# Expert loop: both FFN biases kept resident in SBUF and indexed by the expert number on ScalarE and VectorE, replacing per-tile bias loads

A Trainium2 kernel in raw Bass, reviewed for correctness before it was run.

## The reference

~~~python
import numpy as np
import jax
import jax.numpy as jnp
def _softmax(x, axis=-1):
    return jax.nn.softmax(x, axis=axis)
def _gelu(x):
    return jax.nn.gelu(x, approximate=True)
def _silu(x):
    return jax.nn.silu(x)
def _sigmoid(x):
    return jax.nn.sigmoid(x)
def _layernorm(x, axis=-1, eps=1e-5):
    m = jnp.mean(x, axis=axis, keepdims=True)
    v = jnp.var(x, axis=axis, keepdims=True)
    return (x - m) / jnp.sqrt(v + eps)
def _scatter_add(tgt, idx, src, axis=0):
    return tgt.at[idx].add(src)
def _segment_sum(src, seg, n):
    return jax.ops.segment_sum(src, seg, n)
kernel_name = 'mk_conv_attn_hybrid_d2_conv_nchw256_a6ef21'
def setup_inputs(seed: int = 0):
    np.random.seed(seed)
    _w = jnp.asarray
    def _rec_inputs():
        import jax
        import jax.numpy as jnp
        _gk = jax.random.key(seed)
        x = -0.0002928 + 1 * jax.random.normal(jax.random.fold_in(_gk, 1), (4, 256, 64, 64), jnp.float32)
        return x
    x = _rec_inputs()
    def _L0_conv_setup():
        import jax, jax.numpy as jnp
        import numpy as np
        K_SIZE = 3
        PAD = K_SIZE // 2
        EPS = 1e-05
        def _forward(x, Wq, bq, Wk, bk, Wv, bv, Wo, bo):
            B, C, H, W = x.shape
            mean = jnp.mean(x, axis=(2, 3), keepdims=True)
            var = jnp.var(x, axis=(2, 3), keepdims=True)
            xn = (x - mean) * jax.lax.rsqrt(var + EPS)
            p = jnp.pad(xn, ((0, 0), (0, 0), (PAD, PAD), (PAD, PAD)))
            p = jnp.transpose(p, (0, 2, 3, 1))
            xc = jnp.transpose(xn, (0, 2, 3, 1))
            scale = jnp.asarray(C, x.dtype) ** (-0.5)
            q = (xc @ Wq + bq) * scale
            kf = p @ Wk + bk
            vf = p @ Wv + bv
            Kw = jnp.stack([kf[:, dh:dh + H, dw:dw + W, :] for dh in range(K_SIZE) for dw in range(K_SIZE)], axis=3)
            Vw = jnp.stack([vf[:, dh:dh + H, dw:dw + W, :] for dh in range(K_SIZE) for dw in range(K_SIZE)], axis=3)
            logits = jnp.einsum('bhwc,bhwnc->bhwn', q, Kw)
            attn = jax.nn.softmax(logits, axis=-1)
            ctx = jnp.einsum('bhwn,bhwnc->bhwc', attn, Vw)
            out = ctx @ Wo + bo
            return jnp.transpose(out, (0, 3, 1, 2))
        key = jax.random.key(seed)
        ks = jax.random.split(key, 9)
        B, C, H, W = (4, 256, 64, 64)
        Cout = 256
        sc = 1.0 / np.sqrt(C)
        return {'x': jax.random.normal(ks[0], (B, C, H, W), dtype=jnp.float32), 'Wq': jax.random.normal(ks[1], (C, C), dtype=jnp.float32) * sc, 'bq': jax.random.normal(ks[2], (C,), dtype=jnp.float32) * 0.02, 'Wk': jax.random.normal(ks[3], (C, C), dtype=jnp.float32) * sc, 'bk': jax.random.normal(ks[4], (C,), dtype=jnp.float32) * 0.02, 'Wv': jax.random.normal(ks[5], (C, C), dtype=jnp.float32) * sc, 'bv': jax.random.normal(ks[6], (C,), dtype=jnp.float32) * 0.02, 'Wo': jax.random.normal(ks[7], (C, Cout), dtype=jnp.float32) * sc, 'bo': jax.random.normal(ks[8], (Cout,), dtype=jnp.float32) * 0.02}
    _L0_conv_all = _L0_conv_setup()
    _L0_conv_in = {k: v for k, v in _L0_conv_all.items() if k in ('Wq', 'bq', 'Wk', 'bk', 'Wv', 'bv', 'Wo', 'bo', )}
    del _L0_conv_all
    def _L1_attn_setup():
        import jax, jax.numpy as jnp
        import numpy as np
        ATTWSIZE = 64
        def _windowed_sum(v, w):
            cs = jnp.cumsum(v, axis=1)
            T = v.shape[1]
            shifted = jnp.pad(cs, ((0, 0), (w, 0), (0, 0)))[:, :T, :]
            return cs - shifted
        key = jax.random.key(seed)
        k1, k2, k3 = jax.random.split(key, 3)
        B, T, D, A = (32, 4096, 256, 128)
        x = jax.random.normal(k1, (B, T, D), dtype=jnp.float32)
        Wp = jax.random.normal(k2, (A, D), dtype=jnp.float32) / np.sqrt(D).astype(np.float32)
        bp = jnp.zeros((A,), dtype=jnp.float32)
        Wg = jax.random.normal(k3, (1, A), dtype=jnp.float32) / np.sqrt(A).astype(np.float32)
        return {'x': x, 'Wp': Wp, 'bp': bp, 'Wg': Wg}
    _L1_attn_all = _L1_attn_setup()
    _L1_attn_in = {k: v for k, v in _L1_attn_all.items() if k in ('Wp', 'bp', 'Wg', )}
    del _L1_attn_all
    def _L1_ffn_setup():
        import jax, jax.numpy as jnp
        import numpy as np
        NUM_EXPERTS = 8
        TOP_K = 2
        B, S, D = (8, 8192, 256)
        def _moe(tokens, router_w, w1, b1, w2, b2):
            N = tokens.shape[0]
            E = router_w.shape[0]
            logits = tokens.astype(jnp.float32) @ router_w.astype(jnp.float32).T
            probs = jax.nn.softmax(logits, axis=-1)
            rw, re = jax.lax.top_k(probs, TOP_K)
            if TOP_K > 1:
                rw = rw / jnp.maximum(rw.sum(-1, keepdims=True), 1e-12)
            rw = rw.astype(tokens.dtype)
            combine = jnp.zeros((N, E), tokens.dtype).at[jnp.arange(N)[:, None], re].set(rw)
            out = tokens
            for e in range(E):
                h = jax.nn.gelu(tokens @ w1[e] + b1[e], approximate=False)
                y = h @ w2[e] + b2[e]
                out = out + combine[:, e:e + 1] * y
            return out
        key = jax.random.key(seed)
        ks = jax.random.split(key, 4)
        scale = 1.0 / np.sqrt(D).astype(np.float32)
        return {'input_embeddings': jax.random.normal(ks[0], (B, S, D), jnp.float32), 'router_w': jax.random.normal(ks[1], (NUM_EXPERTS, D), jnp.float32) * scale, 'w1': jax.random.normal(ks[2], (NUM_EXPERTS, D, D), jnp.float32) * scale, 'b1': jnp.zeros((NUM_EXPERTS, D), jnp.float32), 'w2': jax.random.normal(ks[3], (NUM_EXPERTS, D, D), jnp.float32) * scale, 'b2': jnp.zeros((NUM_EXPERTS, D), jnp.float32)}
    _L1_ffn_all = _L1_ffn_setup()
    _L1_ffn_in = {k: v for k, v in _L1_ffn_all.items() if k in ('router_w', 'w1', 'b1', 'w2', 'b2', )}
    del _L1_ffn_all
    return {
        "x": x,
        "L0_conv_Wq": _L0_conv_in["Wq"],
        "L0_conv_bq": _L0_conv_in["bq"],
        "L0_conv_Wk": _L0_conv_in["Wk"],
        "L0_conv_bk": _L0_conv_in["bk"],
        "L0_conv_Wv": _L0_conv_in["Wv"],
        "L0_conv_bv": _L0_conv_in["bv"],
        "L0_conv_Wo": _L0_conv_in["Wo"],
        "L0_conv_bo": _L0_conv_in["bo"],
        "L1_attn_Wp": _L1_attn_in["Wp"],
        "L1_attn_bp": _L1_attn_in["bp"],
        "L1_attn_Wg": _L1_attn_in["Wg"],
        "L1_ffn_router_w": _L1_ffn_in["router_w"],
        "L1_ffn_w1": _L1_ffn_in["w1"],
        "L1_ffn_b1": _L1_ffn_in["b1"],
        "L1_ffn_w2": _L1_ffn_in["w2"],
        "L1_ffn_b2": _L1_ffn_in["b2"],
    }
def reference(x, L0_conv_Wq, L0_conv_bq, L0_conv_Wk, L0_conv_bk, L0_conv_Wv, L0_conv_bv, L0_conv_Wo, L0_conv_bo, L1_attn_Wp, L1_attn_bp, L1_attn_Wg, L1_ffn_router_w, L1_ffn_w1, L1_ffn_b1, L1_ffn_w2, L1_ffn_b2):
    import jax
    import jax.numpy as jnp
    def _L0_conv_ref(x, Wq, bq, Wk, bk, Wv, bv, Wo, bo):
        import jax, jax.numpy as jnp
        import numpy as np
        K_SIZE = 3
        PAD = K_SIZE // 2
        EPS = 1e-05
        def _forward(x, Wq, bq, Wk, bk, Wv, bv, Wo, bo):
            B, C, H, W = x.shape
            mean = jnp.mean(x, axis=(2, 3), keepdims=True)
            var = jnp.var(x, axis=(2, 3), keepdims=True)
            xn = (x - mean) * jax.lax.rsqrt(var + EPS)
            p = jnp.pad(xn, ((0, 0), (0, 0), (PAD, PAD), (PAD, PAD)))
            p = jnp.transpose(p, (0, 2, 3, 1))
            xc = jnp.transpose(xn, (0, 2, 3, 1))
            scale = jnp.asarray(C, x.dtype) ** (-0.5)
            q = (xc @ Wq + bq) * scale
            kf = p @ Wk + bk
            vf = p @ Wv + bv
            Kw = jnp.stack([kf[:, dh:dh + H, dw:dw + W, :] for dh in range(K_SIZE) for dw in range(K_SIZE)], axis=3)
            Vw = jnp.stack([vf[:, dh:dh + H, dw:dw + W, :] for dh in range(K_SIZE) for dw in range(K_SIZE)], axis=3)
            logits = jnp.einsum('bhwc,bhwnc->bhwn', q, Kw)
            attn = jax.nn.softmax(logits, axis=-1)
            ctx = jnp.einsum('bhwn,bhwnc->bhwc', attn, Vw)
            out = ctx @ Wo + bo
            return jnp.transpose(out, (0, 3, 1, 2))
        return _forward(x, Wq, bq, Wk, bk, Wv, bv, Wo, bo)
    def _L1_attn_ref(x, Wp, bp, Wg):
        import jax, jax.numpy as jnp
        import numpy as np
        ATTWSIZE = 64
        def _windowed_sum(v, w):
            cs = jnp.cumsum(v, axis=1)
            T = v.shape[1]
            shifted = jnp.pad(cs, ((0, 0), (w, 0), (0, 0)))[:, :T, :]
            return cs - shifted
        proj = jnp.tanh(jnp.einsum('btd,ad->bta', x, Wp) + bp)
        g = jax.nn.sigmoid(jnp.einsum('bta,oa->bto', proj, Wg))
        wx = g * x
        num = _windowed_sum(wx, ATTWSIZE)
        den = _windowed_sum(g, ATTWSIZE)
        return num / den
    def _L1_ffn_ref(input_embeddings, router_w, w1, b1, w2, b2):
        import jax, jax.numpy as jnp
        import numpy as np
        NUM_EXPERTS = 8
        TOP_K = 2
        B, S, D = (8, 8192, 256)
        def _moe(tokens, router_w, w1, b1, w2, b2):
            N = tokens.shape[0]
            E = router_w.shape[0]
            logits = tokens.astype(jnp.float32) @ router_w.astype(jnp.float32).T
            probs = jax.nn.softmax(logits, axis=-1)
            rw, re = jax.lax.top_k(probs, TOP_K)
            if TOP_K > 1:
                rw = rw / jnp.maximum(rw.sum(-1, keepdims=True), 1e-12)
            rw = rw.astype(tokens.dtype)
            combine = jnp.zeros((N, E), tokens.dtype).at[jnp.arange(N)[:, None], re].set(rw)
            out = tokens
            for e in range(E):
                h = jax.nn.gelu(tokens @ w1[e] + b1[e], approximate=False)
                y = h @ w2[e] + b2[e]
                out = out + combine[:, e:e + 1] * y
            return out
        b, s, d = input_embeddings.shape
        tokens = input_embeddings.reshape(b * s, d)
        return _moe(tokens, router_w, w1, b1, w2, b2).reshape(b, s, d)
    def _gn(v, G=32, eps=1e-5):
        B_, C_, H_, W_ = v.shape
        g = v.reshape(B_, G, C_ // G, H_, W_)
        m = jnp.mean(g, axis=(2, 3, 4), keepdims=True)
        s = jnp.var(g, axis=(2, 3, 4), keepdims=True)
        return ((g - m) / jnp.sqrt(s + eps)).reshape(v.shape)
    def _ln_c(v, eps=1e-6):
        m = jnp.mean(v, axis=1, keepdims=True)
        s = jnp.var(v, axis=1, keepdims=True)
        return (v - m) / jnp.sqrt(s + eps)
    def _ln_t(v, eps=1e-5):
        m = jnp.mean(v, axis=-1, keepdims=True)
        s = jnp.var(v, axis=-1, keepdims=True)
        return (v - m) / jnp.sqrt(s + eps)
    def _to_tokens(v):
        B_, C_, H_, W_ = v.shape
        return v.reshape(B_, C_, H_ * W_).transpose(0, 2, 1)
    def _from_tokens(t, like):
        B_, C_, H_, W_ = like.shape
        return t.transpose(0, 2, 1).reshape(B_, C_, H_, W_)
    x = x + _L0_conv_ref(_gn(x), L0_conv_Wq, L0_conv_bq, L0_conv_Wk, L0_conv_bk, L0_conv_Wv, L0_conv_bv, L0_conv_Wo, L0_conv_bo)
    t = _to_tokens(x)
    t = t + _L1_attn_ref(_ln_t(t), L1_attn_Wp, L1_attn_bp, L1_attn_Wg)
    t = t + _L1_ffn_ref(_ln_t(t), L1_ffn_router_w, L1_ffn_w1, L1_ffn_b1, L1_ffn_w2, L1_ffn_b2)
    x = _from_tokens(t, x)
    return x
_drawn_inputs = setup_inputs
def setup_inputs(seed=0):
    import zlib
    import numpy as np
    out = dict(_drawn_inputs(seed))
    spreads = {'L1_attn_bp': (0.0, 2.0), 'L1_ffn_b1': (0.0, 0.333), 'L1_ffn_b2': (0.0, 0.1)}
    factors = {'L0_conv_bq': 4.208, 'L0_conv_bk': 64.0}
    for name, (base, spread) in spreads.items():
        noise = np.random.default_rng([zlib.crc32(name.encode()), seed]).standard_normal(out[name].shape)
        drawn = base * np.exp(spread * noise) if base else spread * noise
        out[name] = jnp.asarray(drawn.astype(out[name].dtype))
    for name, factor in factors.items():
        out[name] = (out[name] * factor).astype(out[name].dtype)
    return out
~~~

## The kernel before

This version passed the check below.

Parts that the change does not touch are left out, as marked.

~~~python
import concourse.bass as bass
from concourse import mybir
from contextlib import ExitStack
LAG = {"N": -2, "A": -1, "V": -1, "B": 0, "C": 1, "D": 2, "E": 3, "S": 3}
EVERY = {}
def stage_runs(stage, at, blocks):
    return 0 <= at < blocks and at % EVERY.get(stage, 1) == 0
def stage_count(stage, at, blocks):
    return -(-min(max(at, 0), blocks) // EVERY.get(stage, 1))
class Iteration:
    def __init__(self, base, off, blocks):
        self.base, self.off, self.blocks = base, off, blocks
    def runs(self, stage):
        if self.base is not None:
            return True
        return stage_runs(stage, self.off - LAG[stage], self.blocks)
    def block(self, stage):
        at = self.off - LAG[stage]
        return at if self.base is None else self.base * 2 + at
    def pair(self, stage, back=0):
        at = (self.off - LAG[stage] - back) // 2
        return at if self.base is None else self.base + at
# ... lines 23 to 55 left out
def hybrid(nc, x, wqT, wkT, wvT, wo, bq, bk, bv, bo, wpT, bp, wg, rwT, w1, b1, w2, b2, out):
# ... lines 57 to 61 left out
    ALU = mybir.AluOpType
    ACT = mybir.ActivationFunctionType
    AX = mybir.AxisListType
    P = 128
    NI, C, H, W = x.shape
    CC = C // P
    HW = H * W
    NT = NI * HW
    ROWS = 8
    BT = ROWS * W
    KT = BT // P
    IB = H // ROWS
    NB = NI * IB
    PW = W + 2
    NBR = 4 * PW
    REAL = 4 * W
    VC = KT + 1
    EVERY["V"] = IB
    A = wpT.shape[1]
    E = rwT.shape[1]
    WIN = 64
    SCALE = float(C) ** -0.5
    EPS, TOKEN_EPS = 1e-5, 1e-5
    FAR = 1e30
    CAP = NT + BT
    NJ = 2 * NT // BT + E - 1
    SPARE = NJ - 2 * NT // BT
    ROOM = E * CAP + SPARE * BT
# ... lines 90 to 92 left out
    with ctx:
        def sb(name, shape, dt=f32):
            return ctx.enter_context(nc.sbuf_tensor(name, shape, dt))
        def sem(name):
            return ctx.enter_context(nc.semaphore(name))
        def sig(name, order):
            return Signal(sem(name), order)
        CR = C + 6
        sent = nc.dram_tensor("sent", [ROOM, CR], f32).ap()
        blanks = nc.dram_tensor("blanks", [E * BT, CR], f32).ap()
        answers = nc.dram_tensor("answers", [2 * NT + 2 * (E + SPARE) * BT, C], f32).ap()
# ... lines 104 to 133 left out
        XROWS = 3
# ... lines 135 to 140 left out
        m_bank = [ctx.enter_context(nc.psum_tensor(f"m_bank{i}", [P, 512], f32)) for i in range(4)]
        s_bank = [ctx.enter_context(nc.psum_tensor(f"s_bank{i}", [P, 512], f32)) for i in range(2)]
        t_bank = ctx.enter_context(nc.psum_tensor("t_bank", [P, 512], f32))
        o_bank = ctx.enter_context(nc.psum_tensor("o_bank", [P, 512], f32))
        last_blocks = ExitStack()
        def kb(name, shape, dt=f32):
            return last_blocks.enter_context(nc.sbuf_tensor(name, shape, dt))
        WHOLE = 2 * (NB - 2) - (E - 1)
        REST = NJ - WHOLE
# ... lines 150 to 180 left out
        def tb(name, shape, dt=f32):
            return tokens_only.enter_context(nc.sbuf_tensor(name, shape, dt))
# ... lines 183 to 189 left out
        def pb(name, shape, dt=f32):
            return prep.enter_context(nc.sbuf_tensor(name, shape, dt))
# ... lines 192 to 206 left out
        XR = 8
# ... lines 208 to 230 left out
        AHEAD = 14
        EARLY = AHEAD - IB - 2
# ... lines 233 to 420 left out
        def prologue_vector(eng):
# ... lines 422 to 424 left out
            eng.wait_ge(w_in, 16 * 12)
            eng.tensor_copy(bqb[:, :, :], bq_s[:, :, :].broadcast_to([P, CC, P])).then_inc(dve_const, 1)
            eng.wait_ge(pool_const, 23)
            eng.tensor_copy(band_cur[:, :], cur_s[:, :])
# ... lines 429 to 453 left out
        def lb(name, shape, dt=f32):
            return loop1.enter_context(nc.sbuf_tensor(name, shape, dt))
# ... lines 456 to 458 left out
        SEEN = [(img, blk) for img in range(1, NI) for blk in range(IB) if seen_at(img, blk) >= -2]
# ... lines 460 to 469 left out
        TT = 3
# ... lines 471 to 498 left out
        JOBS = ("VV0 AV1 AR0 Epos BX01 AR1 Dtr01 Dtr23 Ctr01 Ctr23 Drouter Cproj AV2 Cgate BX23 AV4 Cwin0 AV3 "
# ... lines 500 to 569 left out
        def blank_rows(eng, rows, number, landed):
            to = rows.rearrange("(p k) c -> p k c", k=KT)
            eng.dma_start(to[:, :, 0:C], blank[:, :, :].broadcast_to([P, KT, C])).then_inc(landed, 16)
            eng.dma_start(to[:, :, C:CR], tail_id[:, number, :, :]).then_inc(landed, 16)
        def fill_tail(eng, e):
# ... lines 575 to 577 left out
        def token_loop_sync(eng):
            enter(eng, 0)
            eng.wait_ge(prepared, 1)
            def body(it):
# ... lines 582 to 593 left out
                if it.base is None and it.off == 0:
                    for dst, src in ((w1_s, w1), (w2_s, w2)):
                        for c in range(CC):
                            eng.dma_start(dst[:, :, c, :].bitcast(f32),
                                          src[:, c * P:(c + 1) * P, :].rearrange("e p n -> p e n"))\
                               .then_inc(w_experts, 16)
                    eng.dma_start(b1_all[:, :, :], b1).then_inc(w_late, 16)
                if it.base is None and it.off == 3:
                    eng.wait_ge(zeroed, 2)
# ... lines 603 to 611 left out
            eng.wait_ge(spares, 32 * SPARE)
            eng.wait_ge(w_late, 16)
            leave(eng, 1)
        def token_loop_tensor(eng):
# ... lines 616 to 722 left out
            def positions(it):
# ... lines 724 to 726 left out
                for j in range(KT):
                    last = eng.matmul(bank[:, (j + 1) * E:(KT + 1) * E].rearrange("p (k e) -> p k e", e=E), onesb[:, :],
                                      chosen[:, j:j + 1, :].broadcast_to([P, KT - j, E]), start=(j == 0), stop=False)
                last = eng.matmul(bank[:, E:KT * E], earlier[:, :], chosen[:, 1:KT, :].rearrange(flat), start=False,
                                  stop=True)
                end(last, "Epos")
# ... lines 733 to 807 left out
        def token_loop_scalar(eng):
# ... lines 809 to 820 left out
            def expo(it, k):
                s_taken[k % 2].wait(eng, it, f"BS{k}")
                eng.activation(ex[:, k % 2, :], sm[:, k % 2, :], ACT.Exp,
                               bias=lowest[:, k:k + 1], scale=-1.0,
                               accum_out=den[:, k:k + 1]).then_inc(exp_ready.sem, 1)
            def take_at(it, k):
                at_full.wait(eng, it, f"BAT{k}")
                eng.activation(at[:, k % 2, :, :].rearrange(flat), t_bank[:, 0:2 * P], ACT.Copy)\
                   .then_inc(at_taken.sem, 1)
            def pair_of(dst, k0):
# ... lines 831 to 833 left out
            def x_taken(it, k0):
                t_ready.wait(eng, it.before(), f"Bt{k0 + 1}")
                take(it, "BX01" if k0 == 0 else "BX23", xt[:, k0:k0 + 2, :].rearrange(flat))
            def value_taken(it, j):
                take(it, "VV0" if j == 0 else f"AV{j}", vv[:, value_slot(it.block("A"), j), :])
            def query_taken(it, co):
                upper(it, f"AR{co}", f"Ah{co}", rT[:, it.parity("A"), 0, co, :], func=ACT.Identity,
                      bias=r_bias[:, co, :])
            def tokens_taken(it, k0):
                job = f"Dtr{k0}{k0 + 1}"
# ... lines 844 to 847 left out
            def gated_rows(it):
                ln1_step.wait(eng, it, "Cms1")
                wx_ready.wait(eng, it.before(), "Cwx3")
                for k in range(KT):
                    last = eng.activation(xn1[:, k, 0:C], tt[:, it.block("C") % TT, k, :], ACT.Identity,
                                          bias=mean_rs[:, k:k + 1], scale=rs[:, 0, k:k + 1])
                last.then_inc(xn1_ready.sem, 1)
            def main_rows(it):
# ... lines 856 to 861 left out
                for cc in range(CC):
                    last = eng.activation(
                        normed[:, cc, W:W + BT], raw[:, slot, cc, W:W + BT], ACT.Identity,
                        bias=b_all[:, cc, img:img + 1], scale=s_all[:, cc, img:img + 1])
                last.then_inc(main_ready.sem, 1)
            def band_upper(it):
# ... lines 868 to 873 left out
            def projected(it):
                take(it, "Cproj", pT[:, :], func=ACT.Tanh, bias=bp_s[:, :])
            def gates_taken(it):
                take(it, "Cgate", eg[:, :], func=ACT.Exp, scale=-1.0)
# ... lines 878 to 883 left out
            def x_biased(it):
                par, slot = it.parity("A"), it.block("A") % XROWS
                for cc in range(CC):
                    last = eng.activation(xb[:, par, cc, :], raw[:, slot, cc, W:W + BT], ACT.Identity,
                                          bias=o_bias[:, cc, :])
                last.then_inc(xb_ready.sem, 1)
            def fallen(it):
# ... lines 891 to 964 left out
        def whole_tiles(eng):
# ... lines 966 to 976 left out
            follow(eng.tensor_copy(tiles_of[:, :], counti[:, :]))
            follow(eng.tensor_tensor(upto[:, :, :], expert_ids[:, :].unsqueeze(2).broadcast_to([P, E, E]),
                                     expert_ids[:, :].unsqueeze(1).broadcast_to([P, E, E]), ALU.is_ge))
            follow(eng.tensor_tensor(upto[:, :, :], upto[:, :, :],
                                     tiles_of[:, :].unsqueeze(1).broadcast_to([P, E, E]), ALU.mult))
            follow(eng.reduce_sum(ends[:, :], upto[:, :, :], AX.X))
            follow(eng.tensor_tensor(past[:, :, :], jvec[:, 0:WHOLE].unsqueeze(2).broadcast_to([P, WHOLE, E]),
                                     ends[:, :].unsqueeze(1).broadcast_to([P, WHOLE, E]), ALU.is_ge))
            follow(eng.tensor_scalar(hop[:, :], tiles_of[:, :], -float(BT), float(CAP), ALU.mult, ALU.add))
            follow(eng.tensor_tensor(hops[:, :, :], past[:, :, :],
                                     hop[:, :].unsqueeze(1).broadcast_to([P, WHOLE, E]), ALU.mult))
            eng.reduce_sum(expert_f[:, 0:WHOLE], past[:, :, :], AX.X)
            follow(eng.reduce_sum(row_f[:, 0:WHOLE], hops[:, :, :], AX.X))
            eng.tensor_tensor(starts[:, :], ends[:, :], tiles_of[:, :], ALU.subtract)
            follow(eng.scalar_tensor_tensor(row_f[:, 0:WHOLE], jvec[:, 0:WHOLE], float(BT), row_f[:, 0:WHOLE], ALU.mult, ALU.add))
            eng.tensor_scalar(starts[:, :], starts[:, :], float(WHOLE), None, ALU.min)
            eng.tensor_copy(expert_i[:, 0:WHOLE], expert_f[:, 0:WHOLE])
            eng.tensor_scalar(ends[:, :], ends[:, :], float(WHOLE), None, ALU.min)
            eng.tensor_copy(begun[:, E:E + 1], base0[:, 0, 0:1])
            follow(eng.tensor_copy(row_i[:, 0:WHOLE], row_f[:, 0:WHOLE]))
            follow(eng.tensor_tensor(begun[:, 0:E], ends[:, :], starts[:, :], ALU.subtract))
        def rest_of_tiles(eng):
# ... lines 999 to 1011 left out
            follow(eng.tensor_tensor(tiles_of[:, :], tiles_of[:, :], begun[:, 0:E], ALU.subtract))
            follow(eng.tensor_tensor(upto2[:, :, :], expert_ids[:, :].unsqueeze(2).broadcast_to([P, E, E]),
                                     expert_ids[:, :].unsqueeze(1).broadcast_to([P, E, E]), ALU.is_ge))
            follow(eng.tensor_tensor(upto2[:, :, :], upto2[:, :, :],
                                     tiles_of[:, :].unsqueeze(1).broadcast_to([P, E, E]), ALU.mult))
            follow(eng.reduce_sum(ends[:, :], upto2[:, :, :], AX.X))
            eng.tensor_scalar(begun_rows[:, :], begun[:, 0:1], float(BT), None, ALU.mult)
            eng.tensor_tensor(hop[:, :], begun[:, 1:E + 1], begun[:, 0:E], ALU.subtract)
            follow(eng.tensor_tensor(past2[:, :, :], jvec[:, 0:REST].unsqueeze(2).broadcast_to([P, REST, E]),
                                     ends[:, :].unsqueeze(1).broadcast_to([P, REST, E]), ALU.is_ge))
            follow(eng.tensor_tensor(hop[:, :], hop[:, :], tiles_of[:, :], ALU.subtract))
            follow(eng.tensor_scalar(hop[:, :], hop[:, :], float(BT), float(CAP), ALU.mult, ALU.add))
            follow(eng.tensor_tensor(hops2[:, :, :], past2[:, :, :],
                                     hop[:, :].unsqueeze(1).broadcast_to([P, REST, E]), ALU.mult))
            eng.reduce_sum(expert_f[:, WHOLE:NJ], past2[:, :, :], AX.X)
            follow(eng.reduce_sum(row_f[:, WHOLE:NJ], hops2[:, :, :], AX.X))
            follow(eng.scalar_tensor_tensor(row_f[:, WHOLE:NJ], jvec[:, 0:REST], float(BT), row_f[:, WHOLE:NJ],
                                            ALU.mult, ALU.add))
            eng.tensor_scalar(expert_f[:, WHOLE:NJ], expert_f[:, WHOLE:NJ], float(E - 1), None, ALU.min)
            follow(eng.tensor_scalar(row_f[:, WHOLE:NJ], row_f[:, WHOLE:NJ], begun_rows[:, :], None, ALU.add))
            eng.tensor_copy(expert_i[:, WHOLE:NJ], expert_f[:, WHOLE:NJ])
            follow(eng.tensor_copy(row_i[:, WHOLE:NJ], row_f[:, WHOLE:NJ]))
            eng.sem_inc(listed, 1)
        def token_loop_vector(eng):
            enter(eng, 0)
# ... lines 1037 to 1044 left out
            eng.memset(xn1[:, :, C:C + 1], 1.0).then_inc(cleared, 1)
            eng.memset(besti[:, :, :].rearrange(flat), 0).then_inc(cleared, 1)
            def done(sgn, last):
                last.then_inc(sgn.sem, 1)
# ... lines 1049 to 1103 left out
            def tokens(it, k):
# ... lines 1105 to 1110 left out
                eng.scalar_tensor_tensor(tt[:, blk % TT, k, :], o_bank[:, 0:C], rden[:, k:k + 1],
                                         xt[:, k, :], ALU.mult, ALU.add).then_inc(t_ready.sem, 1)
            def lower_part(it, job, event, dst, upper_, src, bias=None):
                high.wait(eng, it, event)
                if bias is None:
                    last = eng.tensor_tensor(dst, src, upper_.bitcast(f32), ALU.subtract)
                else:
                    last = eng.scalar_tensor_tensor(dst, src, bias, upper_.bitcast(f32), ALU.add, ALU.subtract)
                last.then_inc(taken[bank_of[job]].sem, 1)
            def query_part(it, co):
# ... lines 1121 to 1145 left out
            def best_of(it):
# ... lines 1147 to 1150 left out
                if image_of(it, 5):
                    group_variance(eng, image_of(it, 5), m_bank[i])
                eng.tensor_copy(logit[:, :, :].rearrange(flat), m_bank[i][:, 0:KT * E])\
                   .then_inc(taken[i].sem, 1)
                alone(eng, (taken[i].sem, taken[i].count(it, "Drouter")))
# ... lines 1156 to 1164 left out
            def choices(it):
                route.wait(eng, it, "Dbesti")
                step(it, route, "Didf", eng.tensor_copy(idf[:, :, :], besti[:, :, 0:2]))
                for j in range(2):
                    last = eng.tensor_tensor(hot[:, j, :, :],
                                             expert_ids[:, :].unsqueeze(1).broadcast_to([P, KT, E]),
                                             idf[:, :, j:j + 1].broadcast_to([P, KT, E]), ALU.is_equal)
                step(it, route, "Dhot", last)
                done(route, eng.tensor_tensor(chosen[:, :, :], hot[:, 0, :, :], hot[:, 1, :, :], ALU.add))
            def placed(it):
                i = bank_of["Epos"]
                full[i].wait(eng, it, "Epos")
                step(it, route, "Ewhere", eng.tensor_tensor(where[:, :, :],
                                              m_bank[i][:, 0:KT * E].rearrange("p (a b) -> p a b", b=E),
                                              base[:, :, :].broadcast_to([P, KT, E]), ALU.add))
                eng.tensor_tensor(base[:, 0, :], base[:, 0, :], m_bank[i][:, KT * E:KT * E + E],
                                  ALU.add).then_inc(route.sem, 1)
# ... lines 1182 to 1313 left out
        def token_loop_gpsimd(eng):
# ... lines 1315 to 1340 left out
            def send(it, k0, k1):
# ... lines 1342 to 1344 left out
                for k in range(k0, k1):
                    for j in range(2):
                        eng.indirect_dma_start(
                            sent, bass.IndirectOffsetOnAxis(slot_s[:, par, j, k:k + 1], 0),
                            tn[:, par, k, :], None).then_inc(scattered[par], 16)
            def halo_rows(it):
# ... lines 1351 to 1388 left out
        loop1.close()
        tokens_only.close()
        loop2 = ExitStack()
        def eb(name, shape, dt=f32):
            return loop2.enter_context(nc.sbuf_tensor(name, shape, dt))
        XIN = 3
        YB = 3
        xin = eb("xin", [P, XIN, KT, CR])
        RING, WS = 8, 4
        dest = eb("dest", [P, KT])
        dest_i = eb("dest_i", [P, RING, KT], i32)
        pick = eb("pick", [P, RING, KT])
        zz = eb("zz", [P, WS, KT, C])
        xh = eb("xh", [P, 2, CC, BT], f32r)
        xl = eb("xl", [P, 2, CC, BT], f32r)
        hid = eb("hid", [P, CC, BT])
        hh = eb("hh", [P, 2, CC, BT], f32r)
        hl = eb("hl", [P, 2, CC, BT], f32r)
        yy = eb("yy", [P, YB, KT, C])
        w1hs = eb("w1hs", [P, WS, CC, C], f32r)
        w1ls = eb("w1ls", [P, WS, CC, C], f32r)
        b1s = eb("b1s", [P, WS, CC])
        b2s = eb("b2s", [P, WS, C])
        LAG.update(L=-3, X=-2, H=0, Y=1, Z=2)
        xT_full = [sig(f"xT_full{i}", f"Xt{i}") for i in range(2)]
        xh_ready = [sig(f"xh_ready{i}", f"Xh{i}") for i in range(2)]
        xl_ready = [sig(f"xl_ready{i}", f"Xl{i}") for i in range(2)]
        h_full = [sig(f"h_full{i}", f"Hf{i}") for i in range(2)]
        hid_ready = [sig(f"hid_ready{i}", f"Hg{i}") for i in range(2)]
        hh_ready = [sig(f"hh_ready{i}", f"Hh{i}") for i in range(2)]
        hl_ready = [sig(f"hl_ready{i}", f"Hl{i}") for i in range(2)]
        y_full = [sig(f"y_full{i}", f"Yf{i}") for i in range(2)]
        y_taken = [sig(f"y_taken{i}", f"Yt{i}") for i in range(2)]
        w_here = [sem(f"w_here{i}") for i in range(WS)]
        dest_ready = sig("dest_ready", "Xf Xd")
        z_ready = sig("z_ready", "Xz")
        y_mixed = sig("y_mixed", "Zm")
        rows_in = [sem(f"rows_in{i}") for i in range(XIN)]
        rows_out = [sem(f"rows_out{i}") for i in range(YB)]
        xT_bank, h_bank, y_bank = (t_bank, o_bank), m_bank[2:4], s_bank
        def tiles_loop(eng, n, body, first=-3):
            for off in range(first, n + 2):
                body(Iteration(None, off, n))
        def entry(eng, table, at, top):
            src = table[0:1, at:at + 1] if isinstance(at, int) else table[0:1, bass.ds(at, 1)]
            return eng.value_load(src, min_val=0, max_val=top)
        def rows_of(dram, row):
            return dram[bass.ds(row, BT), :].rearrange("(p k) c -> p (k c)", k=KT)
        def expert_loop_sync(eng):
            enter(eng, 1)
            for i in range(2):
                eng.wait_ge(scattered[i], 32 * KT * ((NB - 2) // 2))
            def body(it):
                if it.runs("L") and it.block("L") == WHOLE:
                    eng.wait_ge(listed, 1)
                    eng.wait_ge(tails, 16 * E)
                    for i in range(2):
# ... lines 1446 to 1449 left out
                if it.runs("L"):
                    slot = it.block("L") % XIN
                    row = entry(eng, row_i, it.block("L"), ROOM - BT)
                    user = it.before().before()
                    if user.runs("X"):
                        alone(eng, (dest_ready.sem, dest_ready.count(user, "Xd")), (z_ready.sem, z_ready.count(user, "Xz")))
                    xT_full[0].wait(eng, user, "Xt0")
                    xT_full[1].wait(eng, user, "Xt1")
                    eng.dma_start(xin[:, slot, :, :].rearrange(flat), rows_of(sent, row))\
                       .then_inc(rows_in[slot], 16)
                after = it.after()
                if after.runs("H"):
                    at_ = after.block("H")
                    if at_ == 0:
                        eng.wait_ge(split, E)
                    slot, e = at_ % WS, entry(eng, expert_i, at_, E - 1)
                    if at_ >= WS:
                        user = Iteration(None, at_ - WS + LAG["Y"], NJ)
                        alone(eng, (h_full[1].sem, h_full[1].count(user.before(), "Hf1")),
                              (hid_ready[1].sem, hid_ready[1].count(user.before(), "Hg1")),
                              (y_taken[1].sem, y_taken[1].count(user, "Yt1")))
                    eng.dma_start(w1hs[:, slot, :, :].rearrange(flat).bitcast(f32),
                                  w1h[:, bass.ds(e, 1), :, :].rearrange("p e a b -> p (e a b)").bitcast(f32))\
                       .then_inc(w_here[slot], 16)
                    eng.dma_start(w1ls[:, slot, :, :].rearrange(flat).bitcast(f32),
                                  w1l[:, bass.ds(e, 1), :, :].rearrange("p e a b -> p (e a b)").bitcast(f32))\
                       .then_inc(w_here[slot], 16)
                    eng.dma_start(b1s[:, slot, :], b1_all[:, bass.ds(e, 1), :].rearrange("p e a -> p (e a)"))\
                       .then_inc(w_here[slot], 16)
                    eng.dma_start(b2s[:, slot, :], b2[bass.ds(e, 1), :].rearrange("e c -> (e c)").partition_broadcast(P))\
                       .then_inc(w_here[slot], 16)
            tiles_loop(eng, NJ, body)
            leave(eng, 2)
        def expert_loop_gpsimd(eng):
            enter(eng, 1)
            def body(it):
                if it.runs("Z"):
                    at_ = it.block("Z")
                    slot = at_ % YB
                    alone(eng, (y_mixed.sem, y_mixed.count(it, "Zm")))
                    for k in range(KT):
                        eng.indirect_dma_start(
                            answers, bass.IndirectOffsetOnAxis(dest_i[:, at_ % RING, k:k + 1], 0),
                            yy[:, slot, k, :], None).then_inc(rows_out[slot], 16)
            tiles_loop(eng, NJ, body)
            for i in range(YB):
                eng.wait_ge(rows_out[i], 16 * KT * ((NJ - i + YB - 1) // YB))
            leave(eng, 2)
        def expert_loop_tensor(eng, last_positions):
            enter(eng, 1)
            def turn(it):
                slot = it.block("X") % XIN
                eng.wait_ge(rows_in[slot], it.block("X") // XIN * 16 + 16)
                for c in range(CC):
                    xl_ready[c].wait_before(eng, it, f"Xl{c}")
                    for k in range(KT):
                        last = eng.transpose(xT_bank[c][:, k * P:(k + 1) * P],
                                             xin[:, slot, k, c * P:(c + 1) * P], ident[:, :])
                    last.then_inc(xT_full[c].sem, 1)
            def first(it, f):
                par, at_ = it.parity("H"), it.block("H")
                if at_ == 0 and f == 0:
                    eng.wait_ge(split, E)
                    taken[bank_of["Epos"]].wait(eng, Iteration(None, NB + 2, NB), "Epos")
                if f == 0:
                    eng.wait_ge(w_here[at_ % WS], at_ // WS * 64 + 64)
                    for c in range(CC):
                        xl_ready[c].wait(eng, it.before().before(), f"Xl{c}")
                hid_ready[f].wait_before(eng, it, f"Hg{f}")
                fs = slice(f * P, (f + 1) * P)
                n = 0
                for c in range(CC):
                    for w, xx in ((w1hs, xh), (w1hs, xl), (w1ls, xh)):
                        last = eng.matmul(h_bank[f][:, :], w[:, at_ % WS, c, fs], xx[:, par, c, :],
                                          start=(n == 0), stop=(n == 3 * CC - 1))
                        n += 1
                last.then_inc(h_full[f].sem, 1)
            def second(it, half, e):
                par = it.parity("Y")
                if half == 0:
                    for f in range(CC):
                        hl_ready[f].wait(eng, it.before(), f"Hl{f}")
                y_taken[half].wait_before(eng, it, f"Yt{half}")
                for k in range(2):
                    ts = slice((2 * half + k) * P, (2 * half + k + 1) * P)
                    n = 0
                    for f in range(CC):
                        for hx, w in ((hh, w2h), (hh, w2l), (hl, w2h)):
                            rhs = w[:, bass.ds(e, 1), f, :].rearrange("p e c -> p (e c)")
                            last = eng.matmul(y_bank[half][:, k * C:(k + 1) * C], hx[:, par, f, ts], rhs,
                                              start=(n == 0), stop=(n == 3 * CC - 1))
                            n += 1
                last.then_inc(y_full[half].sem, 1)
            def body(it):
                h, y, x_ = it.runs("H"), it.runs("Y"), it.runs("X")
                if h:
                    first(it, 0)
                    first(it, 1)
                if x_:
                    turn(it)
                if y:
                    if it.block("Y") == WHOLE:
                        eng.wait_ge(listed, 1)
                    e = entry(eng, expert_i, it.block("Y"), E - 1)
                    second(it, 0, e)
                    second(it, 1, e)
            body(Iteration(None, -2, NJ))
            last_positions()
            tiles_loop(eng, NJ, body, first=-1)
            leave(eng, 2)
        def expert_loop_scalar(eng):
            enter(eng, 1)
            eng.activation(hid[:, 0, 0:1], ident[:, 0:1], ACT.Gelu)
            def body(it):
                if it.runs("H"):
                    at_ = it.block("H")
                    eng.wait_ge(w_here[at_ % WS], at_ // WS * 64 + 64)
                    for f in range(CC):
                        h_full[f].wait(eng, it, f"Hf{f}")
                        hl_ready[f].wait(eng, it.before(), f"Hl{f}")
                        eng.activation(hid[:, f, :], h_bank[f][:, :], ACT.Gelu, bias=b1s[:, at_ % WS, f:f + 1])\
                           .then_inc(hid_ready[f].sem, 1)
                if it.runs("X"):
                    for c in range(CC):
                        xT_full[c].wait(eng, it, f"Xt{c}")
                        eng.activation(xh[:, it.parity("X"), c, :], xT_bank[c][:, :], ACT.Copy)\
                           .then_inc(xh_ready[c].sem, 1)
                if it.runs("H"):
                    for f in range(CC):
                        hid_ready[f].wait(eng, it, f"Hg{f}")
                        eng.activation(hh[:, it.parity("H"), f, :], hid[:, f, :], ACT.Copy)\
                           .then_inc(hh_ready[f].sem, 1)
                if it.runs("X"):
                    at_ = it.block("X")
                    if at_ >= WS:
                        user = Iteration(None, at_ - WS + LAG["Z"], NJ)
                        y_mixed.wait(eng, user, "Zm")
                    for k in range(KT):
                        row = xin[:, at_ % XIN, k, :]
                        last = eng.activation(zz[:, at_ % WS, k, :], row[:, 0:C], ACT.Identity, bias=row[:, C + 5:C + 6],
                                              scale=row[:, C + 4:C + 5])
                    last.then_inc(z_ready.sem, 1)
            tiles_loop(eng, NJ, body)
            leave(eng, 2)
        def expert_loop_vector(eng, last_rows):
            enter(eng, 1)
            def body(it):
                if it.runs("Z"):
                    at_ = it.block("Z")
                    z_ready.wait(eng, it.before().before().before().before(), "Xz")
                    y_taken[1].wait(eng, it.before(), "Yt1")
                    for k in range(KT):
                        row = yy[:, at_ % YB, k, :]
                        last = eng.scalar_tensor_tensor(row, row, pick[:, at_ % RING, k:k + 1], zz[:, at_ % WS, k, :],
                                                        ALU.mult, ALU.add)
                    last.then_inc(y_mixed.sem, 1)
                if it.runs("X"):
                    par, at_ = it.parity("X"), it.block("X")
                    slot = at_ % XIN
                    eng.wait_ge(rows_in[slot], at_ // XIN * 16 + 16)
                    dest_ready.wait(eng, it.before(), "Xd")
                    eng.scalar_tensor_tensor(dest[:, :], xin[:, slot, :, C + 1], column(expert_f, at_),
                                             xin[:, slot, :, C], ALU.not_equal, ALU.add)
                    eng.scalar_tensor_tensor(pick[:, at_ % RING, :], xin[:, slot, :, C + 1], column(expert_f, at_),
                                             xin[:, slot, :, C + 3], ALU.not_equal, ALU.mult)\
                       .then_inc(dest_ready.sem, 1)
                    dest_ready.wait(eng, it, "Xf")
                    eng.tensor_copy(dest_i[:, at_ % RING, :], dest[:, :])
                    eng.tensor_tensor(pick[:, at_ % RING, :], pick[:, at_ % RING, :], xin[:, slot, :, C + 2], ALU.add)\
                       .then_inc(dest_ready.sem, 1)
                    for c in range(CC):
                        xh_ready[c].wait(eng, it, f"Xh{c}")
                        eng.tensor_tensor(xl[:, par, c, :], xT_bank[c][:, :], xh[:, par, c, :].bitcast(f32),
                                          ALU.subtract).then_inc(xl_ready[c].sem, 1)
                if it.runs("H"):
                    for f in range(CC):
                        hh_ready[f].wait(eng, it, f"Hh{f}")
                        eng.tensor_tensor(hl[:, it.parity("H"), f, :], hid[:, f, :],
                                          hh[:, it.parity("H"), f, :].bitcast(f32),
                                          ALU.subtract).then_inc(hl_ready[f].sem, 1)
                if it.runs("Y"):
                    slot = it.block("Y") % YB
                    at_ = it.block("Y")
                    if at_ >= YB:
                        eng.wait_ge(rows_out[slot], at_ // YB * 16 * KT)
                    eng.wait_ge(w_here[at_ % WS], at_ // WS * 64 + 64)
                    for half in range(2):
                        y_full[half].wait(eng, it, f"Yf{half}")
                        eng.tensor_tensor(yy[:, slot, 2 * half:2 * half + 2, :],
                                          y_bank[half][:, :].rearrange("p (k c) -> p k c", k=2),
                                          b2s[:, at_ % WS:at_ % WS + 1, :].broadcast_to([P, 2, C]),
                                          ALU.add).then_inc(y_taken[half].sem, 1)
            body(Iteration(None, -2, NJ))
            last_rows()
            body(Iteration(None, -1, NJ))
            rest_of_tiles(eng)
            tiles_loop(eng, NJ, body, first=0)
            leave(eng, 2)
        loop2.close()
        LAG.update(K=0)
        loop3 = ExitStack()
        def cb(name, shape, dt=f32):
            return loop3.enter_context(nc.sbuf_tensor(name, shape, dt))
        GOT, FIN = 4, 3
        got = cb("got", [P, GOT, KT, 2, C])
        tot = cb("tot", [P, 2, KT, C])
        fin = cb("fin", [P, FIN, CC, 2 * BT])
        tot_ready = sig("tot_ready", "Kt")
        f_full = [sig(f"f_full{i}", f"Kf{i}") for i in range(2)]
        f_taken = [sig(f"f_taken{i}", f"Kk{i}") for i in range(2)]
        got_in = [sem(f"got_in{i}") for i in range(GOT)]
        fin_out = [sem(f"fin_out{i}") for i in range(FIN)]
# ... lines 1662 to 1698 left out
        def output_loop_scalar(eng):
            enter(eng, 2)
            ALONE = NB - 2
            def stored(blk):
                return blk // 2 if blk < ALONE else ALONE // 2 + blk - ALONE
            def body(it):
                if it.runs("K"):
# ... lines 1706 to 1714 left out
                    if blk >= ALONE or half == 1:
                        for i in range(CC):
                            f_taken[i].wait(eng, it, f"Kk{i}")
                        first, size = (blk, BT) if blk >= ALONE else (blk - 1, 2 * BT)
                        dst = ov[:, :, bass.ds(first // IB, 1), bass.ds(first % IB * BT, size)]
                        eng.dma_start(dst, fin[:, n % FIN, :, 0:size]).then_inc(fin_out[n % FIN], 16)
            tiles_loop(eng, NB, body)
# ... lines 1722 to 1756 left out
_INS = ["x", "wqT", "wkT", "wvT", "wo", "bq", "bk", "bv", "bo", "wpT", "bp", "wg", "rwT", "w1", "b1", "w2", "b2"]
def kernel(x, L0_conv_Wq, L0_conv_bq, L0_conv_Wk, L0_conv_bk, L0_conv_Wv, L0_conv_bv, L0_conv_Wo, L0_conv_bo,
# ... lines 1759 to 1768 left out
    given = dict(
        x=x, wqT=turned(L0_conv_Wq), wkT=turned(L0_conv_Wk), wvT=turned(L0_conv_Wv), wo=L0_conv_Wo,
        bq=by_partition(L0_conv_bq), bk=by_partition(L0_conv_bk), bv=by_partition(L0_conv_bv),
        bo=by_partition(L0_conv_bo), wpT=turned(L1_attn_Wp), bp=by_partition(L1_attn_bp), wg=turned(L1_attn_Wg),
        rwT=turned(L1_ffn_router_w), w1=L1_ffn_w1, b1=by_partition(L1_ffn_b1), w2=L1_ffn_w2, b2=L1_ffn_b2)
    nc = bacc.Bacc("TRN2", target_bir_lowering=False, num_devices=1)
    arrays, args = {}, {}
    for name in _INS:
        a = np.ascontiguousarray(given[name])
        arrays[f"in_{name}"] = a
        args[name] = nc.dram_tensor(f"in_{name}", a.shape, mybir.dt.from_np(a.dtype), kind="ExternalInput").ap()
    shape = arrays["in_x"].shape
    args["out"] = nc.dram_tensor("out_x", shape, mybir.dt.float32, kind="ExternalOutput").ap()
# ... lines 1782 to 1785 left out
~~~

## The change

For each expert tile, four DMAs used to count on its weight slot's semaphore `w_here`: two halves of w1 and two small bias loads. The change drops the two bias loads. The first bias is read straight from the resident `b1_all`, and all of `b2` is broadcast once into a new `b2_all`. ScalarE and VectorE load the expert number from `expert_i` themselves and use it as a register offset, so each weight slot's semaphore now counts two DMAs per tile.

~~~diff
--- before.py
+++ after.py
@@ -1406,10 +1406,10 @@
         hl = eb("hl", [P, 2, CC, BT], f32r)
         yy = eb("yy", [P, YB, KT, C])
         w1hs = eb("w1hs", [P, WS, CC, C], f32r)
         w1ls = eb("w1ls", [P, WS, CC, C], f32r)
-        b1s = eb("b1s", [P, WS, CC])
-        b2s = eb("b2s", [P, WS, C])
+        b2_all = eb("b2_all", [P, E, C])
+        b2_in = sem("b2_in")
         LAG.update(L=-3, X=-2, H=0, Y=1, Z=2)
         xT_full = [sig(f"xT_full{i}", f"Xt{i}") for i in range(2)]
         xh_ready = [sig(f"xh_ready{i}", f"Xh{i}") for i in range(2)]
         xl_ready = [sig(f"xl_ready{i}", f"Xl{i}") for i in range(2)]
@@ -1473,12 +1473,11 @@
                        .then_inc(w_here[slot], 16)
                     eng.dma_start(w1ls[:, slot, :, :].rearrange(flat).bitcast(f32),
                                   w1l[:, bass.ds(e, 1), :, :].rearrange("p e a b -> p (e a b)").bitcast(f32))\
                        .then_inc(w_here[slot], 16)
-                    eng.dma_start(b1s[:, slot, :], b1_all[:, bass.ds(e, 1), :].rearrange("p e a -> p (e a)"))\
-                       .then_inc(w_here[slot], 16)
-                    eng.dma_start(b2s[:, slot, :], b2[bass.ds(e, 1), :].rearrange("e c -> (e c)").partition_broadcast(P))\
-                       .then_inc(w_here[slot], 16)
+                    if at_ == 0:
+                        eng.dma_start(b2_all[:, :, :].rearrange(flat), b2.rearrange("e c -> (e c)").partition_broadcast(P))\
+                           .then_inc(b2_in, 16)
             tiles_loop(eng, NJ, body)
             leave(eng, 2)
         def expert_loop_gpsimd(eng):
             enter(eng, 1)
@@ -1511,9 +1510,9 @@
                 if at_ == 0 and f == 0:
                     eng.wait_ge(split, E)
                     taken[bank_of["Epos"]].wait(eng, Iteration(None, NB + 2, NB), "Epos")
                 if f == 0:
-                    eng.wait_ge(w_here[at_ % WS], at_ // WS * 64 + 64)
+                    eng.wait_ge(w_here[at_ % WS], at_ // WS * 32 + 32)
                     for c in range(CC):
                         xl_ready[c].wait(eng, it.before().before(), f"Xl{c}")
                 hid_ready[f].wait_before(eng, it, f"Hg{f}")
                 fs = slice(f * P, (f + 1) * P)
@@ -1562,13 +1561,17 @@
             eng.activation(hid[:, 0, 0:1], ident[:, 0:1], ACT.Gelu)
             def body(it):
                 if it.runs("H"):
                     at_ = it.block("H")
-                    eng.wait_ge(w_here[at_ % WS], at_ // WS * 64 + 64)
+                    if at_ == 0:
+                        eng.wait_ge(w_late, 16)
+                    if at_ == WHOLE:
+                        eng.wait_ge(listed, 1)
+                    e = entry(eng, expert_i, at_, E - 1)
                     for f in range(CC):
                         h_full[f].wait(eng, it, f"Hf{f}")
                         hl_ready[f].wait(eng, it.before(), f"Hl{f}")
-                        eng.activation(hid[:, f, :], h_bank[f][:, :], ACT.Gelu, bias=b1s[:, at_ % WS, f:f + 1])\
+                        eng.activation(hid[:, f, :], h_bank[f][:, :], ACT.Gelu, bias=b1_all[:, bass.ds(e, 1), f:f + 1].rearrange("p e a -> p (e a)"))\
                            .then_inc(hid_ready[f].sem, 1)
                 if it.runs("X"):
                     for c in range(CC):
                         xT_full[c].wait(eng, it, f"Xt{c}")
@@ -1593,8 +1596,10 @@
             leave(eng, 2)
         def expert_loop_vector(eng, last_rows):
             enter(eng, 1)
             def body(it):
+                if it.runs("Y"):
+                    e = entry(eng, expert_i, it.block("Y"), E - 1)
                 if it.runs("Z"):
                     at_ = it.block("Z")
                     z_ready.wait(eng, it.before().before().before().before(), "Xz")
                     y_taken[1].wait(eng, it.before(), "Yt1")
@@ -1631,14 +1636,15 @@
                     slot = it.block("Y") % YB
                     at_ = it.block("Y")
                     if at_ >= YB:
                         eng.wait_ge(rows_out[slot], at_ // YB * 16 * KT)
-                    eng.wait_ge(w_here[at_ % WS], at_ // WS * 64 + 64)
+                    if at_ == 0:
+                        eng.wait_ge(b2_in, 16)
                     for half in range(2):
                         y_full[half].wait(eng, it, f"Yf{half}")
                         eng.tensor_tensor(yy[:, slot, 2 * half:2 * half + 2, :],
                                           y_bank[half][:, :].rearrange("p (k c) -> p k c", k=2),
-                                          b2s[:, at_ % WS:at_ % WS + 1, :].broadcast_to([P, 2, C]),
+                                          b2_all[:, bass.ds(e, 1), :].broadcast_to([P, 2, C]),
                                           ALU.add).then_inc(y_taken[half].sem, 1)
             body(Iteration(None, -2, NJ))
             last_rows()
             body(Iteration(None, -1, NJ))
~~~

## The check

The check is the build for the chip, then a run in the instruction-level simulator with its race detector on. The run must end, and the outputs must be finite and agree with the reference within bounds. The ways it can end:

A. it passes
B. a data race: two accesses to the same memory (SBUF, PSUM or DRAM) that nothing orders, a PSUM bank conflict among them
C. a semaphore race: a wait that different increments can meet, or an increment or clear that is not ordered with a wait and can change what the wait sees
D. deadlock or hang: instructions wait on each other for ever, whether the build finds the cycle, the simulator stops, or the run times out
E. NaN or inf turns up in an output or on the way
F. wrong values: finite, but they differ from the reference by more than the check allows
G. a read of memory that was never written or still holds another tile's data, or an access out of bounds
H. the build refuses the kernel: no space, an operand or instruction that the hardware rules do not allow, or a check of the builder such as low-precision accumulation
I. the chip stops the program with an error

## The review, before the run

Sizes: NB = 32, WHOLE = 2·30 − 7 = 53, NJ = 64 + 7 = 71, REST = 18, WS = 4.

**`w_here` counts.** Two DMAs per use of a slot now increment it, so use n ends at 32n + 32. TensorE waits for `at_ // WS * 32 + 32`, which matches. The ScalarE and VectorE waits that used 64 are gone; no visible wait keeps the old count. Sync reloads a slot only after `h_full[1]` of tile `at_ - WS`, which follows TensorE's wait on that slot. Increments of a later use therefore cannot satisfy an earlier wait. The `hid_ready` and `y_taken` terms there are now stricter than needed, and harmless.

**`b2_all`.** There is one writer, the DMA under `if at_ == 0`, with one increment of 16 on the new `b2_in`. VectorE waits `b2_in >= 16` at Y block 0 (off 1); sync issues the DMA at off −1, so there is no cycle. Both sides have 8·256 = 2048 elements per partition, so every byte is written before any read. The buffer is never rewritten. Its SBUF space was freed by the token phase. The DMA comes after sync's `enter(eng, 1)` and the `scattered` waits, as the old `b2s` load did.

**`b1_all`.** It is loaded in the token loop on `w_late`. Sync already waits for 16 before `leave(eng, 1)`, and ScalarE now waits for it at tile 0. The old code read the same buffer throughout this loop, so it is still allocated. The removed copy used `b1_all[:, bass.ds(e, 1), :]` as a row of CC values, so `[e, f]` is the same value as `b1s[:, slot, f]`.

**`expert_i` on ScalarE.** Entries 0..52 come from `whole_tiles`. Sync already reads the `row_i` written beside them, behind `enter(eng, 1)` and waits unrelated to the table. Entries 53..70 come from `rest_of_tiles`, and ScalarE waits `listed` at `at_ == WHOLE`, as TensorE does. VectorE raises `listed` before off 0, so the wait at off 53 cannot deadlock.

**`expert_i` on VectorE.** There is no `listed` wait, but VectorE wrote the table itself. The Trainium skill, "VectorE: DVE Perf Modes", warns that same-engine read-after-write is not safe without a wait. Here `rest_of_tiles` ends with `follow(eng.tensor_copy(row_i...))`, issued after the `expert_i` copy and before `listed` is raised. Other engines already rely on that completion. Entry 53 is read at off 54, many completed VectorE waits later. Tile 0 at off 1 is likewise far behind `whole_tiles`.

**Index lifetime.** `e` is loaded at the top of the vector body when Y runs and is used in the Y part of the same call, for the same block. ScalarE uses its value for block H. The two hold different registers, and neither leaks across trips.

**PSUM and other buffers.** The `h_bank` and `y_bank` waits, `yy` against `rows_out`, and `hid` against `hl_ready` are untouched. The removed `w_here` waits guarded only `b1s` and `b2s`.

**Build: operands.** A register offset on a tensor operand has a precedent in `w2h[:, bass.ds(e, 1), f, :]`, including a rearrange that folds a one-element axis with a larger step. The new ACT bias `b1_all[:, bass.ds(e, 1), f:f + 1].rearrange(...)` is a pointer operand with a register offset. No visible line does the same. It is [P, 1] fp32, the form a bias needs, but this is the place that deserves the least trust.

**Build: space.** `b2_all` takes 8192 bytes per partition, where `b1s` and `b2s` took 32 + 4096, a growth of 4064. The loop's own buffers come to about 101 KiB. The Trainium skill, "SBUF — State Buffer", gives about 208 KiB usable. The weights and the last-block buffers share that space and are only partly visible, but the token phase needs room of its own in the same region. One more semaphore is unlikely to matter.

**Numerics.** The bias values and operations are the same, so results should not move.

Chances: A 77%, B 4%, C 2%, D 2%, E 0.5%, F 2%, G 2%, H 9.5%, I 1%.

Forecast: A

## The result

The version passed the check. It also gave the right result on a Trainium2 chip.

## Why

The run decides the main point: the build accepted the version, the simulator ended cleanly with its race detector on, and the chip gave the right result. What follows is read from the code. The slips named were not run.

**`w_here`.** Each use of a weight slot now has two DMAs with `.then_inc(w_here[slot], 16)`, so use n ends at 32n + 32. TensorE waits for `at_ // WS * 32 + 32`, with `n = at_ // WS`. For `at_ >= WS`, sync first waits for `h_full[1]` of tile `at_ - WS`. TensorE raises that only after its own wait on the slot, so only one use of a slot is in flight and no later increment can meet an earlier wait.

Leaving the old 64 in that wait would have hung the loop. In code order, TensorE's `eng.wait_ge(w_here[...])` stands before the matmuls of `first` that raise `h_full`. Sync's wait on `h_full[1]` stands before the DMAs that refill the slot. At tile 0 TensorE would wait for 64 with only 32 coming. The next increments of slot 0 belong to tile 4, whose load waits for `h_full[1]` of tile 0.

**`b2_all`.** One DMA fills it, under `if at_ == 0` in sync, and one wait, `eng.wait_ge(b2_in, 16)`, stands before VectorE's first use at Y block 0. Blocks 1 to 70 follow that wait in VectorE's program order, and the buffer is not written again in this loop, so no guard between tiles is needed. Its order against the buffers that hold the same bytes before the loop rests on `enter` and `leave`. The removed wait for 64 had covered `b2s`. Dropping it without adding `b2_in` would have left VectorE with no direct wait for the `b2_all` DMA before the first add.

**`b1_all`.** It is written once on `w_late`, which sync awaits before `leave(eng, 1)` and ScalarE awaits at tile 0. The old code read the same buffer by DMA throughout this loop, so its lifetime already reached this far. The slice `[:, bass.ds(e, 1), f:f + 1]` picks the value that `b1s[:, slot, f:f + 1]` held.

**Expert numbers.** Entries 0 to 52 are written in `whole_tiles`, entries 53 to 70 in `rest_of_tiles`. ScalarE reads entry 53 at off 53, behind `if at_ == WHOLE: eng.wait_ge(listed, 1)`. VectorE calls `rest_of_tiles` before `tiles_loop(eng, NJ, body, first=0)`, so `listed` is raised long before and the wait cannot hang. VectorE has no such wait: it wrote entries 53 to 70 itself in `rest_of_tiles`, a `follow` stands after the `expert_i` copy there, and it reads entry 53 only at off 54, behind many later waits.

From tile 1 on, ScalarE also waits on `hl_ready` of the tile before, which VectorE raises only after `rest_of_tiles`. The `listed` wait may therefore be a second guard rather than the only one. A version without it was not run.

**Matching block and expert.** ScalarE loads `e` for `at_ = it.block("H")`. VectorE loads it for `it.block("Y")` at the top of `body`, and nothing in that body assigns `e` again. Loading the H block on VectorE would have paired each tile with the next tile's `b2`, which is wrong wherever neighbouring tiles belong to different experts; for the last tile it would have asked for entry 71, past the table's last entry, 70.

**Build.** `b2_all` costs 8192 bytes per partition against 4128 for the two slot buffers, and it fitted. An activation bias at a register offset was accepted.

The evidence does not settle what `enter`, `leave` and `follow` wait for, since their bodies are left out. The ordering of `whole_tiles` before ScalarE's first read rests on the clean race detector and on sync reading `row_i` behind the same `enter(eng, 1)`. No timing is shown, so any gain in speed is open.

## On a chip

Nothing shown says whether the simulator would catch a stale read by VectorE of the `expert_i` entries that VectorE wrote; the Trainium skill's "VectorE: DVE Perf Modes" page reports stale same-engine reads on trn2 without a semaphore. Here the code puts `follow` and many later waits in between, and the chip run gave the right result. How often it was run is not shown.

## The review in hindsight

The forecast was right. The deciding step was the recount of `w_here`: "Two DMAs per use of a slot now increment it, so use n ends at 32n + 32", checked against the one wait that remains, together with the note that the removed waits "guarded only `b1s` and `b2s`". The two replacement guards, `b2_in` and `w_late`, were then each matched to the load that fills the buffer.

The place trusted least, the activation bias at a register offset, could not be settled from the code shown; the build and the chip settled it. One small gap: on ScalarE the review credits only `listed` for entries 53 to 70. It does not mention that the `hl_ready` waits already place those reads after `rest_of_tiles`.

## What to carry to other kernels

When a load is taken out of a group that shares one semaphore, recount the increments per use and change every wait on that semaphore; then list what each removed wait protected and name the guard that replaces it. For a buffer that is filled once, check that each reading engine's first use is ordered after the fill's full increment, that the fill comes after the last use of those bytes by earlier buffers, and that nothing rewrites them while they are still read. When an engine begins to read an index table by itself, check which engine wrote each range, what orders that write before the first read, and that the index belongs to the same block as the data it is combined with.
